# A change to a kernel

A Trainium2 kernel in raw Bass. Each change is traced through the code before it is run; then its result is given, and at the end why.

## The inputs

From the reference program:

~~~python
kernel_name = 'mk_conv_seq_d2_conv_nchw192_r2_618e9b'
~~~

The reference program's inputs, by name, type and shape:

~~~text
x: float32 [4, 96, 32, 32]
L0_conv_gamma: float32 [96]
L0_conv_beta: float32 [96]
L0_conv_W_in: float32 [96, 384]
L0_conv_conv_w: float32 [192, 4]
L0_conv_conv_b: float32 [192]
L0_conv_W_xproj: float32 [192, 38]
L0_conv_W_dt: float32 [6, 192]
L0_conv_b_dt: float32 [192]
L0_conv_A_log: float32 [192, 16]
L0_conv_D: float32 [192]
L0_conv_W_out: float32 [192, 96]
L1_conv_bn_gamma: float32 [96]
L1_conv_bn_beta: float32 [96]
L1_conv_qkv_w: float32 [288, 96]
L1_conv_qkv_b: float32 [288]
L1_conv_dm_w: float32 [49, 32, 7, 7]
L1_conv_dm_b: float32 [49]
L1_conv_rel_bias: float32 [49, 6]
L1_conv_proj_w: float32 [96, 96]
L1_conv_proj_b: float32 [96]
L1_conv_c1_w: float32 [384, 96]
L1_conv_c1_b: float32 [384]
L1_conv_c2_w: float32 [96, 384]
L1_conv_c2_b: float32 [96]
~~~

## The kernel

This version passes the check below. Parts that the changes do not touch are left out, as marked.

~~~python
from contextlib import ExitStack
import concourse.bass as bass
from concourse import mybir
import numpy as np
F32 = mybir.dt.float32
BF16 = mybir.dt.bfloat16
ALU = mybir.AluOpType
ACT = mybir.ActivationFunctionType
AX = mybir.AxisListType
B, C, H, W = 4, 96, 32, 32
L = H * W
HALF = L // 2
E_IN, N_ST, RANK, TAPS = 192, 16, 6, 4
PAD = TAPS - 1
E_LO, E_HI = 128, E_IN - 128
PAIR_ROWS = E_HI
LN_EPS = 1e-5
A_RING, H_RING, HC_RING, C_RING, SUM_LAG = 3, 3, 4, 4, 3
ROWS = 3 * 2 * N_ST + RANK
LOADS = [4, 7, 12, 8]
HEADS, HD, WIN = 6, 16, 7
K2 = WIN * WIN
R = WIN // 2
HP = H + 2 * R
V_ROW = HD * HP
# ... lines 26 to 39 stand in the diff
def cols(th, n=HALF):
    return slice(th * n, (th + 1) * n)
TILE_ORDER = [("L", 0, 0), ("L", 1, 0), ("H", 0, 0), ("L", 0, 1), ("L", 1, 1), ("H", 0, 1),
              ("L", 2, 0), ("H", 1, 0), ("L", 3, 0), ("L", 2, 1), ("H", 1, 1), ("L", 3, 1)]
# ... lines 44 to 70 left out
DONE_AT = {p[1:]: p[0] + STEPS.get(p[1], 1) for p in PLAN}
CONVS = [j[1] for j in JOBS if j[0] == "conv" and j[2] == 0]
SEQS = [j[1:3] for j in JOBS if j[0] == "xp" and j[3] == 0]
# ... lines 74 to 80 left out
def tile_seqs(t):
    kind, i, d = TILE_ORDER[t]
# ... lines 83 to 85 left out
def mamba(nc, t, x1, c_d):
    with ExitStack() as ctx:
        def sb(name, shape, dt=F32):
            return ctx.enter_context(nc.sbuf_tensor(name, shape, dt))
        def ps(name, shape):
            return ctx.enter_context(nc.psum_tensor(name, shape, F32))
        def sem(name):
            return ctx.enter_context(nc.semaphore(name))
# ... lines 94 to 102 left out
        ident = sb("ident", [128, 128])
# ... lines 104 to 125 left out
        loaded = [sem(f"loaded{i}") for i in range(4)]
        set_up = sem("set_up")
        a_exp = sem("a_exp")
        job_done = sem("job_done")
        left_act = sem("left_act")
        left_dve = sem("left_dve")
# ... lines 132 to 158 left out
        def bank(*job):
            return f_ps[:, J(*job) % 2, :]
        def left(eng, n):
            same = [j for j in JOBS[:n] if (j[0] == "out") == (JOBS[n - 1][0] == "out")]
            eng.wait_ge(left_dve if JOBS[n - 1][0] == "out" else left_act, len(same))
# ... lines 164 to 168 left out
        def _(sp):
            def both(column, name):
# ... lines 171 to 191 left out
            for k in range(UNITS):
# ... lines 193 to 198 left out
                kind, i, d = TILE_ORDER[tile]
# ... lines 200 to 210 left out
        def _(pe):
            def free(n):
                if n > 2:
                    left(pe, n - 2)
# ... lines 215 to 224 left out
            def conv_job(tile, th, j):
                kind, i, d = TILE_ORDER[tile]
# ... lines 227 to 231 left out
                if kind == "L":
                    mm = pe.matmul(out, w_taps[:, j, 0:E_LO], xn[:, i, s:s + HALF], start=(j == 0),
                                   stop=(j == TAPS - 1))
                else:
                    for part in range(2):
                        mm = pe.matmul(out[E_HI * part:E_HI * part + E_HI, :], w_taps[:, j, E_LO:E_IN],
# ... lines 238 to 240 left out
            def xp_job(b, d, th, part):
                out = bank("xp", b, d, th)[0:ROWS, :]
                low, high = tile_of("L", b, d), tile_of("H", b // 2, d)
# ... lines 244 to 247 left out
                else:
                    pe.wait_ge(xr_ready, CONVS.index(high) + 1)
                    rows = tile_rows(high, b)
                    pe.matmul(out, w_x[rows, 1, :], xr_of(high)[rows, cols(th)], start=False,
                              stop=True).then_inc(job_done, 1)
            def dt_job(tile, th):
# ... lines 254 to 256 left out
                for b, d in tile_seqs(tile):
                    left(pe, J("xp", b, d, 1))
                    w = w_dt[rank, 0:E_LO] if kind_of(tile) == 0 else w_dt[rank, E_LO:E_IN]
                    mm = pe.matmul(bank("dt", tile, th)[tile_rows(tile, b), :], w,
# ... lines 261 to 360 left out
        def _(act):
# ... lines 362 to 410 left out
                        act.wait_ge(spread, N_ST * (tile_of("H", 0, d) + 1))
# ... lines 412 to 443 left out
            def front(k):
                for at, name, *job in PLAN:
                    done = DONE_AT[(name, *job)]
# ... lines 447 to 528 left out
        def rest(engine, eng, i):
            b, d = SEQS[i]
            slot = seq_slot(b, d)
# ... lines 532 to 535 left out
        def lowest(engine, eng, i):
            slot = seq_slot(*SEQS[i])
# ... lines 538 to 554 left out
        def dt_times_x(engine, eng, tile):
            eng.wait_ge(soft, 5 * tile + 4)
            eng.wait_ge(xr_ready, CONVS.index(tile) + 1)
            engine.tensor_tensor(u[:, tile % 2, :], dt[:, tile % 2, :], xr_of(tile), ALU.mult).then_inc(soft, 1)
        @block.gpsimd
        def _(pool):
            def skip(g):
                f, r = group_tiles(g)
                pool.wait_ge(soft, 5 * (r + 1))
                nc.gpsimd.tensor_tensor(xr_of(f), xr_of(f), xr_of(r), ALU.add).then_inc(skip_sum, 1)
            def front(k):
                for at, name, *job in PLAN:
                    done = DONE_AT[(name, *job)]
# ... lines 568 to 587 left out
            def read_out(k):
# ... lines 589 to 592 left out
                nc.gpsimd.tensor_tensor(hc[:, k % HC_RING, :], h[:, k % H_RING, :], c_rep[:, k % C_RING, :],
                                        ALU.mult).then_inc(hc_done, 1)
# ... lines 595 to 598 left out
        def _(dve):
            def add_out(g, b, th):
                dve.wait_ge(job_done, J("out", g, b, th))
                nc.vector.scalar_tensor_tensor(out=x1[:, b, cols(th)], in0=bank("out", g, b, th)[0:C, :], scalar=0.5,
                                               in1=x1[:, b, cols(th)], op0=ALU.mult, op1=ALU.add)\
                    .then_inc(left_dve, 1)
            def gate(g):
                f, r = group_tiles(g)
                kind = kind_of(f)
                dve.wait_ge(summed, N_ST * (r + 1))
                dve.wait_ge(skip_sum, g + 1)
                nc.vector.scalar_tensor_tensor(out=y_ps[:, :], in0=xr_of(f), scalar=d_skip[:, kind:kind + 1],
                                               in1=y_ps[:, :], op0=ALU.mult, op1=ALU.add).then_inc(y_skip, 1)
                dve.wait_ge(y_skip, g + 1)
                dve.wait_ge(z_ready, g + 1)
                nc.vector.tensor_tensor(y[:, g % 3, :], y_ps[:, :], z[:, :], ALU.mult).then_inc(gated, 1)
# ... lines 615 to 621 left out
            def scan(k):
# ... lines 623 to 627 left out
                nc.vector.tensor_tensor_scan(
                    scan_order(h[:, k % H_RING, :], d), scan_order(a[:, k % A_RING, :], d),
                    scan_order(bu[:, k % 2, :], d), 0.0, ALU.mult, ALU.add).then_inc(scanned, 1)
# ... lines 631 to 641 left out
            dve.wait_ge(loaded[1], 16 * LOADS[1])
# ... lines 643 to 649 left out
            dve.wait_ge(loaded[2], 16 * LOADS[2])
# ... lines 651 to 653 left out
            nc.vector.tensor_scalar(a_neg[:, :, :], a_neg[:, :, :], -1.0, None, ALU.mult).then_inc(set_up, 1)
# ... lines 655 to 661 left out
            dve.wait_ge(loaded[3], 16 * LOADS[3])
# ... lines 663 to 665 left out
                front(k)
            gate(5)
            for _, *job in LAST:
# ... lines 669 to 675 stand in the diff
        def ps(name, shape):
            return ctx.enter_context(nc.psum_tensor(name, shape, F32))
        def sem(name):
            return ctx.enter_context(nc.semaphore(name))
        qkv_w = sb("qkv_w", [C, 3 * C])
        qkv_s = sb("qkv_s", [C, 3 * C])
        qkv_b = sb("qkv_b", [128, 3])
        qkv_bias = sb("qkv_bias", [128, 3])
        qkv_scale = sb("qkv_scale", [128, 3])
        bn = sb("bn", [C, 3])
# ... lines 686 to 727 stand in the diff
        sides = sem("sides")
        v_stored = [sem(f"v_stored{b}") for b in range(B)]
        at_in = [sem(f"at_in{i}") for i in range(2)]
# ... lines 731 to 735 left out
        pv = sem("pv")
        pp = sem("pp")
        normed = sem("normed")
        o_stored = sem("o_stored")
        o_in = sem("o_in")
# ... lines 741 to 761 stand in the diff
        def by_dve(name):
            return name[0] == "bias" or name[0] == "mlp" and name[2] not in range(2, 8)
# ... lines 764 to 861 stand in the diff
                if job > G_BANKS:
# ... lines 863 to 868 stand in the diff
                m, th = i // 2, i % 2
                w = (slice(0, 128), slice(128, 192), slice(192, 288))[m]
# ... lines 871 to 887 stand in the diff
                free(n)
                if i < 2:
                    if i == 0:
                        pe.wait_ge(o_in, 16 * (b + 1))
                    pe.matmul(bank(n)[0:C, :], proj_w[:, :], o[:, cols(i)], start=True, stop=True)\
                        .then_inc(job_done, 1)
                elif i < 8:
                    m, th = (i - 2) % 3, (i - 2) // 3
                    left(pe, ("mlp", b, th))
                    pe.matmul(bank(n)[:, :], c1_w[:, 128 * m:128 * m + 128], x1[:, b, cols(th)], start=True,
                              stop=True).then_inc(job_done, 1)
                else:
                    th = i - 8
                    left(pe, ("mlp", b, 4 + 3 * th))
                    for m in range(3):
                        mm = pe.matmul(bank(n)[0:C, :], c2_w[:, m, :], up[:, m, cols(th)], start=(m == 0),
                                       stop=(m == 2))
# ... lines 905 to 923 stand in the diff
        @block.scalar
        def _(act):
            def qkv(b, i):
# ... lines 927 to 960 stand in the diff
                act.wait_ge(exped, j + 1)
                if j:
                    act.wait_ge(pv, row_start(j - 1, DVE_ROWS[j - 1] - 1) + 1)
                nc.scalar.activation(e_rows(0, DVE_ROWS[j]), at[:, j % 2, 0:WIN * DVE_ROWS[j], :], ACT.Copy)\
                    .then_inc(e_copied, 1)
            def mlp(b):
                for i in range(2, 8):
                    n = JOB["mlp", b, i]
                    m, th = (i - 2) % 3, (i - 2) // 3
                    act.wait_ge(job_done, n)
                    nc.scalar.activation(up[:, m, cols(th)], g_ps[:, n % G_BANKS, :], ACT.Gelu,
# ... lines 972 to 1016 stand in the diff
                for n, dy in enumerate(range(DVE_ROWS[j], WIN)):
                    base = pp_before(j) + max(5 * n - 1, 0)
                    if n == 0 and j:
# ... lines 1020 to 1031 stand in the diff
            for n in range(2 * B):
                nc.vector.bn_stats(bn_stats[:, n, :], x1[:, n // 2, cols(n % 2)]).then_inc(bn_step, 1)
            dve.wait_ge(bn_step, 2 * B)
# ... lines 1035 to 1037 left out
            dve.wait_ge(loaded[0], 16 * L1_LOADS[0])
            dve.wait_ge(bn_step, BN_VAR + 2)
            nc.vector.tensor_tensor(bn_scale[:, :], bn_scale[:, :], bn[:, 0:1], ALU.mult).then_inc(bn_step, 1)
            dve.wait_ge(bn_step, BN_VAR + 3)
            nc.vector.tensor_tensor(bn_shift[:, :], bn_mv[:, 0:1], bn_scale[:, :], ALU.mult).then_inc(bn_step, 1)
# ... lines 1043 to 1056 stand in the diff
                dve.wait_ge(job_done, n)
                if i >= 8:
                    left(dve, ("mlp", b, i - 8))
                nc.vector.scalar_tensor_tensor(out=x1[:, b, cols(i % 2)], in0=g_ps[0:C, n % G_BANKS, :],
# ... lines 1061 to 1067 stand in the diff
                    .then_inc(soft, 1)
# ... lines 1069 to 1074 stand in the diff
                    .then_inc(soft, 1)
                dve.wait_ge(soft, 3 * j + 2)
                nc.vector.reciprocal(den[:, 1, :], den[:, 0, :]).then_inc(soft, 1)
# ... lines 1078 to 1116 stand in the diff
def constants():
    center = np.stack([np.eye(C) - 1.0 / C, np.full((C, C), 1.0 / C)], 1)
    q_scale = np.ones((128, 3))
    q_scale[:, 0:2] = np.tile(np.repeat([HD ** -0.5, 1.0], HD), 4)[:, None]
    return {"center": center, "ident": np.eye(128), "pick": np.tile(np.eye(2 * N_ST, N_ST), (3, 1)),
            "qkv_scale": q_scale}
def kernel(**inputs):
# ... lines 1124 to 1126 left out
    def col(v):
        return v.reshape(-1, 1)
    order = [s * C + hd * HD + c for hd in range(HEADS) for s in range(2) for c in range(HD)] + \
        list(range(2 * C, 3 * C))
    xp_order = 3 * list(range(RANK, RANK + 2 * N_ST)) + list(range(RANK))
    arrays = {
        "x": g["x"].reshape(B, C, L), "gamma": col(g["gamma"]), "beta": col(g["beta"]), "W_in": g["W_in"],
        "conv_w": g["conv_w"].T.reshape(1, TAPS * E_IN), "conv_b": col(g["conv_b"]), "W_xproj": g["W_xproj"][:, xp_order],
        "W_dt": g["W_dt"], "b_dt": col(g["b_dt"]), "D": col(g["D"]), "W_out": g["W_out"],
# ... lines 1136 to 1142 stand in the diff
    }
    arrays.update({k: v.astype(np.float32) for k, v in constants().items()})
    nc = _bacc.Bacc("TRN2", target_bir_lowering=False, num_devices=1)
    t, feed = {}, {}
    for name, v in arrays.items():
        v = np.ascontiguousarray(v)
        feed[f"in_{name}"] = v
        t[name] = nc.dram_tensor(f"in_{name}", v.shape, F32, kind="ExternalInput").ap()
# ... lines 1151 to 1154 left out
~~~

## The check

Each version is built for the chip and then run in the instruction-level simulator with its race detector on. The run must end, and the outputs must be finite and agree with the reference within bounds. A version can fail by a data race, a semaphore race, a deadlock, NaN or inf, wrong values, a read of memory that it has not written, or a refusal by the build. The simulator fills memory that was never written with NaN and refuses most reads of bytes that still belong to an earlier tile. The race detector takes semaphore waits and drains, with what follows from them, as order. Queue order serves between TensorE's matmuls and transposes, except in the row-tile case below; on another engine it does not order a compute instruction's write after an earlier compute instruction's read, whatever the distance. It also counts as data races, when nothing orders them, two engines on one PSUM bank and 32-partition quadrant, reads included; two matmuls from different row tiles of one tiling mode into one bank and quadrant; and two Pool instructions in which different Q7 cores both read or both write the same 16 partitions, the cores being counted from each operand's start partition. A wait on an engine's compute instruction covers its earlier compute instructions. Most reads of SBUF or PSUM bytes last written under another tensor's name are refused, padding included.

## Change 1, to the kernel above

~~~diff
--- before.py
+++ after.py
@@ -26,14 +26,16 @@
 IMAGES = B * HEADS
 PAIRS = IMAGES // 2
 TILES = IMAGES // 4
-X4_ROWS = H + 4
-X4_RING = 6
+HH = HP // 2
+X4_RING = 4
 G_BANKS = 2
 BN_EPS = 1e-5
 BN_VAR, BN_DONE = 2 * B + 1, 2 * B + 7
-L1_LOADS = [7, 12]
+L1_LOADS = [7, 13]
 DVE_ROWS = (4, 4, 4, 4, 4, 4)
-DVE_MLP = {(4, 7): ((0, 0),), (5, 0): ((0, 8),), (5, 1): ((1, 0),), (5, 2): ((1, 8),), (5, 3): ((2, 0),), (5, 7): ((2, 8),)}
+DVE_MLP = {(4, 0): ((0, 0),), (4, 1): ((0, 8),), (4, 2): ((1, 0),), (4, 3): ((1, 8),), (5, 2): ((2, 0),),
+           (5, 3): ((2, 8),)}
+EXP_AFTER = (1, 3, 6, 8, 10)
 LAST_TILE = [(HEADS * b + HEADS - 1) // 4 for b in range(B)]
 def scan_order(ap, direction):
     return ap if direction == 0 else ap[:, ::-1]
@@ -669,7 +671,7 @@
                 add_out(*job)
             left(dve, len(JOBS))
 def attention(nc, t, x1, scratch):
-    scores_d, v_d, o_d = scratch
+    scores_d, v_d, o_d, qk_d = scratch
     with ExitStack() as ctx:
         def sb(name, shape, dt=F32):
             return ctx.enter_context(nc.sbuf_tensor(name, shape, dt))
@@ -686,42 +688,49 @@
         bn_stats = sb("bn_stats", [C, 2 * B, nc.vector.BN_STATS_DIM])
         bn_mv = sb("bn_mv", [C, nc.vector.BN_AGGR_DIM])
         bn_scale, bn_shift = sb("bn_scale", [C, 1]), sb("bn_shift", [C, 1])
-        w_up = sb("w_up", [128, WIN, 64])
-        w_low = sb("w_low", [96, WIN, 64])
+        w_even = sb("w_even", [128, WIN, 64])
+        w_odd = sb("w_odd", [128, WIN, 64])
+        w_both = sb("w_both", [128, WIN, 64])
+        eye = sb("eye", [128, 128])
         rel = sb("rel", [128, HEADS // 2])
         dm_b = sb("dm_b", [128, 1])
         proj_w, proj_b = sb("proj_w", [C, C]), sb("proj_b", [C, 1])
         c1_w, c1_b = sb("c1_w", [C, 4 * C]), sb("c1_b", [128, 3])
         c2_w, c2_b = sb("c2_w", [128, 3, C]), sb("c2_b", [C, 1])
-        qk = sb("qk", [128, 2, 2, HP, HP])
+        qk = sb("qk", [128, 2, 4, HH, HP])
         v = sb("v", [C, 2, H, HP])
-        zeros = sb("zeros", [IMAGES, R * V_ROW])
-        x4 = sb("x4", [128, X4_RING, X4_ROWS, HP])
-        sc = sb("sc", [128, 2, L])
+        x4 = sb("x4", [128, X4_RING, 3, H // 2, HP])
+        sc = sb("sc", [128, 2, 3, HALF])
         at = sb("at", [128, 2, K2, W])
         den = sb("den", [128, 2, W])
         vw = sb("vw", [128, 2, WIN, HD, HP])
         prod_v = sb("prod_v", [128, WIN, HD, W])
         prod_p = sb("prod_p", [128, WIN, HD, W])
+        zeros = prod_p[0:IMAGES].rearrange("p k c x -> p (k c x)")[:, 0:R * V_ROW]
         acc_p = sb("acc_p", [128, HD, W])
         o_t = sb("o_t", [128, HD, W])
         o = sb("o", [C, L])
         up = sb("up", [128, 3, L])
         sc_ps = ps("sc_ps", [128, 2, HALF])
-        e_ps = ps("e_ps", [128, 3 * HALF])
-        acc_ps = ps("acc_ps", [128, HALF])
-        mx = e_ps[:, 3 * HALF - W:]
-        acc_v = acc_ps.rearrange("p (c x) -> p c x", x=W)
+        e_ps = ps("e_ps", [128, 2 * HALF])
+        acc_ps = ps("acc_ps", [128, 2 * HALF])
         g_ps = ps("g_ps", [128, G_BANKS, HALF])
+        mx = e_ps[:, 2 * HALF - W:]
+        acc_v = acc_ps.rearrange("p (k c x) -> p k c x", k=2, x=W)
         loaded = [sem(f"l1_loaded{i}") for i in range(2)]
         padded = sem("padded")
         zeroed = sem("zeroed")
         bn_step = sem("bn_step")
         rel_ready = sem("rel_ready")
+        w_ready = sem("w_ready")
         job_done = sem("g_done")
         left_act = sem("left_act")
         left_dve = sem("left_dve")
-        x4_in = [sem(f"x4_in{i}") for i in range(X4_RING // 2)]
+        differed = sem("differed")
+        odd_stored = [sem(f"odd_stored{m}") for m in range(2)]
+        dif_stored = [sem(f"dif_stored{m}") for m in range(2)]
+        odd_in = [sem(f"odd_in{i}") for i in range(2)]
+        dif_in = [sem(f"dif_in{i}") for i in range(2)]
         scored = sem("scored")
         sc_out = sem("sc_out")
         sc_stored = [sem(f"sc_stored{i}") for i in range(2)]
@@ -741,21 +750,17 @@
         out_s = sem("out_stored")
         block = ctx.enter_context(nc.Block())
         def pv_before(j):
-            return sum(8 * n for n in DVE_ROWS[:j])
+            return sum(5 * n + 2 for n in DVE_ROWS[:j])
         def row_start(j, r):
-            return pv_before(j) + max(8 * r - 1, 0)
+            return pv_before(j) + 5 * r
+        def pp_before(j):
+            return sum(5 * (WIN - n) - 1 for n in DVE_ROWS[:j])
         def e_rows(lo, hi):
             return e_ps[:, WIN * W * lo:WIN * W * hi].rearrange("p (k x) -> p k x", x=W)
-        def pp_before(j):
-            return sum(5 * (WIN - n) - 1 for n in DVE_ROWS[:j])
         def job_list():
-            seq = [("bias", m) for m in range(3)]
-            for b in range(B):
-                if b == 0:
-                    seq += [("qkv", 0, i) for i in range(6)]
-                for p in range(3 * b, 3 * b + 3):
-                    if p == 3 * b and b + 1 < B:
-                        seq += [("qkv", b + 1, i) for i in range(6)]
+            seq = [("bias", 0), ("qkv", 0, 0), ("qkv", 0, 1), ("bias", 1), ("qkv", 0, 2), ("qkv", 0, 3), ("bias", 2),
+                   ("qkv", 0, 4), ("qkv", 0, 5)]
+            seq += [("qkv", b, i) for b in range(1, B) for i in range(6)]
             seq += [("mlp", b, i) for b in range(B) for i in range(10)]
             return {name: n + 1 for n, name in enumerate(seq)}
         JOB = job_list()
@@ -764,98 +769,124 @@
         def left(eng, name):
             mine = [n for n in JOB if by_dve(n) == by_dve(name)]
             eng.wait_ge(left_dve if by_dve(name) else left_act, mine.index(name) + 1)
+        def load_odd(eng, image):
+            b, hd = divmod(image, HEADS)
+            p, slot = image // 2, image % X4_RING
+            eng.wait_ge(odd_stored[hd // 4], 16 * (b + 1))
+            src = qk_d[image, 0, 0]
+            eng.dma_start(x4[:, slot, 0, :, :].rearrange("p y x -> p (y x)"),
+                          bass.AP(src.tensor, src.offset, [[HP, 4], [3 * HH * HP, 2 * HD], [1, H // 2 * HP]]))\
+                .then_inc(odd_in[p % 2], 16)
+        def load_dif(eng, image):
+            b, hd = divmod(image, HEADS)
+            p, slot = image // 2, image % X4_RING
+            eng.wait_ge(dif_stored[hd // 4], 16 * (b + 1))
+            for plane, taps in ((1, 4), (2, 3)):
+                src = qk_d[image, 0, plane]
+                eng.dma_start(x4[0:32 * taps, slot, plane, :, :].rearrange("p y x -> p (y x)"),
+                              bass.AP(src.tensor, src.offset, [[HP, taps], [3 * HH * HP, 2 * HD], [1, H // 2 * HP]]))\
+                    .then_inc(dif_in[p % 2], 16)
         @block.sync
         def _(sp):
             first = [(qkv_w[:, :], t["qkv_w"]), (qkv_b[:, 0:1], t["qkv_b"][0:128]),
                      (qkv_b[0:64, 1:2], t["qkv_b"][128:192]), (qkv_b[0:C, 2:3], t["qkv_b"][192:288]),
                      (qkv_scale[:, :], t["qkv_scale"]), (bn[:, 0:1], t["bn_gamma"]), (bn[:, 1:2], t["bn_beta"])]
-            second = [(w_up[:, :, 0:K2], t["dm_w"][0:128]), (w_low[:, :, 0:K2], t["dm_w"][128:224])]
+            second = [(w_even[:, :, 0:K2], t["dm_w"][0:128]), (w_odd[0:96, :, 0:K2], t["dm_w"][128:224]),
+                      (eye[:, :], t["ident"])]
             for i in range(2):
                 rows = slice(64 * i, 64 * i + K2)
                 second += [(rel[rows, :], t["rel_bias"][:, i::2]), (dm_b[rows, :], t["dm_b"])]
-            second += [(proj_w[:, :], t["proj_w"]), (proj_b[:, :], t["proj_b"]), (c1_w[:, :], t["c1_w"]),
-                       (c1_b[:, :], t["c1_b"]), (c2_w[:, :, :], t["c2_w"]), (c2_b[:, :], t["c2_b"])]
-            assert [len(first), len(second)] == L1_LOADS
-            with nc.allow_non_contiguous_dma(reason="small weights"):
-                for loads, done in zip((first, second), loaded):
-                    for dst, src in loads:
-                        sp.dma_start(dst, src).then_inc(done, 16)
-                    if loads is first:
-                        sp.wait_ge(padded, 1)
-            sp.wait_ge(zeroed, 2)
-            for side in (0, R + H):
-                sp.dma_start(v_d[:, side:side + R].rearrange("i r c x -> i (r c x)"), zeros[:, :])\
-                    .then_inc(sides, 16)
-            def put_x4(p):
-                b = p // 3
-                if p % 3 != 1:
-                    left(sp, ("qkv", b, 1 if p % 3 == 0 else 3))
-                if p >= X4_RING // 2:
-                    sp.wait_ge(scored, 2 * (p - X4_RING // 2) + 2)
-                for i in range(2):
-                    hd = 2 * (p % 3) + i
-                    for j in range(4):
-                        rows = X4_ROWS if j < 3 else H
-                        sp.dma_start(x4[32 * j:32 * j + 32, (2 * p + i) % X4_RING, 0:rows, :],
-                                     qk[32 * (hd % 4):32 * (hd % 4) + 32, hd // 4, b % 2, j:j + rows, :])\
-                            .then_inc(x4_in[p % (X4_RING // 2)], 16)
+            third = [(proj_w[:, :], t["proj_w"]), (proj_b[:, :], t["proj_b"]), (c1_w[:, :], t["c1_w"]),
+                     (c1_b[:, :], t["c1_b"]), (c2_w[:, :, :], t["c2_w"]), (c2_b[:, :], t["c2_b"])]
+            assert [len(first), len(second) + len(third)] == L1_LOADS
+            def store_odd(b, m):
+                heads = (4, 2)[m]
+                left(sp, ("qkv", b, 2 * m + 1))
+                sp.dma_start(qk_d[HEADS * b + 4 * m:HEADS * b + 4 * m + heads, :, 0].rearrange("i c n -> (i c) n"),
+                             qk[0:32 * heads, m, 0, :, :].rearrange("p y x -> p (y x)"))\
+                    .then_inc(odd_stored[m], 16)
+            def store_dif(b, m):
+                heads = (4, 2)[m]
+                sp.wait_ge(differed, 2 * (2 * b + m) + 2)
+                sp.dma_start(qk_d[HEADS * b + 4 * m:HEADS * b + 4 * m + heads, :, 1:].rearrange("i c s n -> (i c) s n"),
+                             qk[0:32 * heads, m, 2:4, :, :].rearrange("p s y x -> p s (y x)"))\
+                    .then_inc(dif_stored[m], 16)
             def store_v(b):
                 left(sp, ("qkv", b, 5))
                 for hd in range(HEADS):
                     sp.dma_start(v_d[HEADS * b + hd, R:R + H].rearrange("y c x -> c y x"),
                                  v[HD * hd:HD * hd + HD, b % 2, :, :]).then_inc(v_stored[b], 16)
             def load_tile(j):
-                for i in range(2):
-                    sp.wait_ge(sc_stored[i], 32 * (j + 1))
                 if j >= 2:
                     sp.wait_ge(pv, pv_before(j - 1))
                     sp.wait_ge(pp, pp_before(j - 1))
+                for i in range(2):
+                    sp.wait_ge(sc_stored[i], 32 * (j + 1))
                 for i in range(4):
-                    sp.dma_start(at[32 * i:32 * i + 32, j % 2, :, :],
-                                 scores_d[4 * j + i].rearrange("k (y x) -> y k x", x=W)).then_inc(at_in[j % 2], 16)
+                    src = scores_d[4 * j + i]
+                    for e in range(2):
+                        sp.dma_start(at[32 * i + 16 * e:32 * i + 16 * e + 16, j % 2, :, :],
+                                     src[:, e].rearrange("k (r x) -> r k x", x=W)).then_inc(at_in[j % 2], 16)
                 sp.wait_ge(sides, 32)
                 for b in range(4 * j // HEADS, (4 * j + 3) // HEADS + 1):
                     sp.wait_ge(v_stored[b], 16 * HEADS)
                 for i in range(4):
                     src = v_d[4 * j + i]
-                    win = bass.AP(src.tensor, src.offset, [[V_ROW, H], [1, WIN * V_ROW]])
+                    win = bass.AP(src.tensor, src.offset, [[V_ROW, 2], [2 * V_ROW, H // 2], [1, WIN * V_ROW]])
                     sp.dma_start(vw[32 * i:32 * i + 32, j % 2].rearrange("p r c x -> p (r c x)"), win)\
                         .then_inc(vw_in[j % 2], 16)
             def store_o(j):
                 sp.wait_ge(normed, j + 1)
                 for i in range(4):
-                    sp.dma_start(o_d[4 * j + i].rearrange("c (y x) -> y c x", x=W), o_t[32 * i:32 * i + 32, :, :])\
-                        .then_inc(o_stored, 16)
+                    for e in range(2):
+                        sp.dma_start(o_d[4 * j + i].rearrange("c (r e x) -> e r c x", e=2, x=W)[e],
+                                     o_t[32 * i + 16 * e:32 * i + 16 * e + 16, :, :]).then_inc(o_stored, 16)
             def load_o(b):
-                sp.wait_ge(o_stored, 64 * ((HEADS * b + HEADS - 1) // 4 + 1))
+                sp.wait_ge(o_stored, 128 * (LAST_TILE[b] + 1))
                 if b:
                     sp.wait_ge(job_done, JOB["mlp", b - 1, 1])
                 sp.dma_start(o[:, :], o_d[HEADS * b:HEADS * (b + 1)].rearrange("i c n -> (i c) n")).then_inc(o_in, 16)
-            put_x4(0)
-            put_x4(1)
+            with nc.allow_non_contiguous_dma(reason="small weights"):
+                for dst, src in first:
+                    sp.dma_start(dst, src).then_inc(loaded[0], 16)
+                sp.wait_ge(padded, 1)
+                for dst, src in second:
+                    sp.dma_start(dst, src).then_inc(loaded[1], 16)
+            sp.wait_ge(zeroed, 1)
+            store_odd(0, 0)
+            load_odd(sp, 0)
+            store_dif(0, 0)
+            load_odd(sp, 2)
+            load_dif(sp, 0)
+            load_dif(sp, 2)
+            with nc.allow_non_contiguous_dma(reason="small weights"):
+                for dst, src in third:
+                    sp.dma_start(dst, src).then_inc(loaded[1], 16)
+            store_odd(0, 1)
+            store_dif(0, 1)
+            sp.wait_ge(zeroed, 3)
+            for side in (0, R + H):
+                sp.dma_start(v_d[:, side:side + R].rearrange("i r c x -> i (r c x)"), zeros).then_inc(sides, 16)
             store_v(0)
-            put_x4(2)
-            for p in range(PAIRS):
-                if p + 3 < PAIRS:
-                    put_x4(p + 3)
-                if p % 3 == 0 and p // 3 + 1 < B:
-                    store_v(p // 3 + 1)
-                if p % 2:
-                    load_tile(p // 2)
-                if p % 2 == 0 and p >= 4:
-                    store_o(p // 2 - 2)
-                    if p // 2 - 2 == LAST_TILE[0]:
-                        load_o(0)
-            load_o(1)
-            for j in range(TILES - 2, TILES):
+            for b in range(1, B):
+                for m in range(2):
+                    store_odd(b, m)
+                    store_dif(b, m)
+                store_v(b)
+                if b < 3:
+                    load_tile(b - 1)
+            for j in range(TILES):
                 store_o(j)
-                load_o(LAST_TILE.index(j))
+                if j in LAST_TILE:
+                    load_o(LAST_TILE.index(j))
+                if j + 2 < TILES:
+                    load_tile(j + 2)
             for b in range(B):
                 for th in range(2):
                     left(sp, ("mlp", b, 8 + th))
                     sp.dma_start(t["out"][b][:, cols(th)], x1[:, b, cols(th)]).then_inc(out_s, 16)
             sp.wait_ge(out_s, 32 * B)
-            sp.wait_ge(o_stored, 16 * IMAGES)
+            sp.wait_ge(o_stored, 32 * IMAGES)
         @block.tensor
         def _(pe):
             def free(job):
@@ -863,6 +894,12 @@
                     left(pe, list(JOB)[job - G_BANKS - 1])
             def bank(job):
                 return g_ps[:, job % G_BANKS, :]
+            def bias(m):
+                n = JOB["bias", m]
+                free(n)
+                w = (slice(0, 128), slice(128, 192), slice(192, 288))[m]
+                pe.matmul(bank(n)[0:w.stop - w.start, 0:1], qkv_w[:, w], bn_shift[:, :], start=True,
+                          stop=True).then_inc(job_done, 1)
             def qkv(b, i):
                 n = JOB["qkv", b, i]
                 free(n)
@@ -871,17 +908,22 @@
                 pe.matmul(bank(n)[0:w.stop - w.start, :], qkv_s[:, w], x1[:, b, cols(th)], start=True,
                           stop=True).then_inc(job_done, 1)
             def score(p):
-                pe.wait_ge(x4_in[p % 3], 16 * 8 * (p // 3 + 1))
-                for th in range(2):
-                    if p >= 1:
-                        pe.wait_ge(sc_out, 2 * (p - 1) + th + 1)
+                both, even, odd = 3 * p, 3 * p + 1, 3 * p + 2
+                for n, w, rows, plane in ((both, w_both, 128, 0), (even, w_even, 128, 1), (odd, w_odd, 96, 2)):
+                    if n == both:
+                        pe.wait_ge(odd_in[p % 2], 32 * (p // 2 + 1))
+                    if n == even:
+                        pe.wait_ge(dif_in[p % 2], 64 * (p // 2 + 1))
+                    if n >= 2:
+                        pe.wait_ge(sc_out, n - 1)
                     for dx in range(WIN):
-                        for w, rows, y0 in ((w_up, 128, 0), (w_low, 96, 4)):
-                            for i in range(2):
-                                y = 16 * th + y0
-                                mm = pe.matmul(sc_ps[64 * i:64 * i + 64, th, :], w[:, dx, :],
-                                               x4[0:rows, (2 * p + i) % X4_RING, y:y + 16, dx:dx + W],
-                                               start=(dx == 0 and y0 == 0), stop=(dx == WIN - 1 and y0 == 4))
+                        for i in range(2):
+                            mm = pe.matmul(sc_ps[64 * i:64 * i + 64, n % 2, :], w[0:rows, dx, :],
+                                           x4[0:rows, (2 * p + i) % X4_RING, plane, :, dx:dx + W],
+                                           start=(dx == 0), stop=(n == both and dx == WIN - 1))
+                    if n != both:
+                        pe.wait_ge(sc_out, both + 1)
+                        mm = pe.matmul(sc_ps[:, n % 2, :], eye[:, :], sc[:, p % 2, 2, :], start=False, stop=True)
                     mm.then_inc(scored, 1)
             def mlp(b, i):
                 n = JOB["mlp", b, i]
@@ -905,19 +947,18 @@
                     mm.then_inc(job_done, 1)
             pe.wait_ge(loaded[0], 16 * L1_LOADS[0])
             pe.wait_ge(bn_step, BN_DONE)
-            for m, w in enumerate((slice(0, 128), slice(128, 192), slice(192, 288))):
-                n = JOB["bias", m]
-                free(n)
-                pe.matmul(bank(n)[0:w.stop - w.start, 0:1], qkv_w[:, w], bn_shift[:, :], start=True,
-                          stop=True).then_inc(job_done, 1)
-            for i in range(6):
-                qkv(0, i)
-            pe.wait_ge(loaded[1], 16 * L1_LOADS[1])
+            for m in range(3):
+                bias(m)
+                for i in range(2):
+                    qkv(0, 2 * m + i)
+            pe.wait_ge(loaded[1], 16 * 7)
+            pe.wait_ge(w_ready, 1)
             for p in range(PAIRS):
                 score(p)
-                if p % 3 == 0 and p // 3 + 1 < B:
+                if p + 1 < B:
                     for i in range(6):
-                        qkv(p // 3 + 1, i)
+                        qkv(p + 1, i)
+            pe.wait_ge(loaded[1], 16 * L1_LOADS[1])
             for b in range(B):
                 for i in range(10):
                     mlp(b, i)
@@ -927,34 +968,44 @@
                 n = JOB["qkv", b, i]
                 m, th = i // 2, i % 2
                 act.wait_ge(job_done, n)
-                y0 = 16 * th
                 rows = (128, 64, C)[m]
-                src = g_ps[0:rows, n % G_BANKS, :].rearrange("p (y x) -> p y x", x=W)
+                src = g_ps[0:rows, n % G_BANKS, :]
                 if m < 2:
-                    if b >= 2 and i == 0:
-                        for s in x4_in:
-                            act.wait_ge(s, 16 * 8 * (b - 1))
-                    dst = qk[0:rows, m, b % 2, R + y0:R + y0 + 16, R:R + W]
+                    if b and th == 0:
+                        act.wait_ge(odd_stored[m], 16 * b)
+                        act.wait_ge(differed, 2 * (2 * b - 2 + m) + 2)
+                    at0 = qk[0:rows, m, 0, 8 * th + 1, R:R + W]
+                    dst = bass.AP(at0.tensor, at0.offset, [list(at0.ap[0]), [HH * HP + HP, 2], [HP, 8], [1, W]])
+                    src = src.rearrange("p (t u x) -> p u t x", u=2, x=W)
                 else:
                     if b >= 2 and th == 0:
                         act.wait_ge(v_stored[b - 2], 16 * HEADS)
-                    dst = v[:, b % 2, y0:y0 + 16, R:R + W]
+                    dst = v[:, b % 2, 16 * th:16 * th + 16, R:R + W]
+                    src = src.rearrange("p (y x) -> p y x", x=W)
                 nc.scalar.activation(dst, src, ACT.Identity, bias=qkv_bias[0:rows, m:m + 1],
                                      scale=qkv_scale[0:rows, m:m + 1]).then_inc(left_act, 1)
             def store_scores(p):
                 if p == 0:
                     act.wait_ge(rel_ready, 1)
-                for th in range(2):
-                    act.wait_ge(scored, 2 * p + th + 1)
-                    if p >= 2 and th == 0:
+                for q, plane in enumerate((2, 0, 1)):
+                    act.wait_ge(scored, 3 * p + q + 1)
+                    if p >= 2 and q == 0:
                         act.wait_ge(sc_stored[p % 2], 32 * (p // 2))
-                    nc.scalar.activation(sc[:, p % 2, cols(th)], sc_ps[:, th, :], ACT.Identity,
-                                         bias=rel[:, p % 3:p % 3 + 1]).then_inc(sc_out, 1)
-                    if p % 2 == 0 and p and th == 0:
-                        exps(p // 2 - 1)
-                act.wait_ge(sc_out, 2 * p + 2)
+                    if q == 0:
+                        nc.scalar.activation(sc[:, p % 2, plane, :], sc_ps[:, (3 * p + q) % 2, :], ACT.Identity,
+                                             bias=rel[:, p % 3:p % 3 + 1]).then_inc(sc_out, 1)
+                    else:
+                        nc.scalar.activation(sc[:, p % 2, plane, :], sc_ps[:, (3 * p + q) % 2, :], ACT.Copy)\
+                            .then_inc(sc_out, 1)
+                act.wait_ge(sc_out, 3 * p + 3)
                 for i in range(2):
-                    act.dma_start(scores_d[2 * p + i], sc[64 * i:64 * i + K2, p % 2, :]).then_inc(sc_stored[p % 2], 16)
+                    act.dma_start(scores_d[2 * p + i], sc[64 * i:64 * i + K2, p % 2, 0:2, :])\
+                        .then_inc(sc_stored[p % 2], 16)
+            def load_x4(p):
+                for i in range(2):
+                    load_odd(act, 2 * p + i)
+                for i in range(2):
+                    load_dif(act, 2 * p + i)
             def exps(j):
                 act.wait_ge(less, j + 1)
                 nc.scalar.activation(at[:, j % 2], at[:, j % 2], ACT.Exp).then_inc(exped, 1)
@@ -972,45 +1023,54 @@
                                          bias=c1_b[:, m:m + 1]).then_inc(left_act, 1)
             act.wait_ge(bn_step, BN_VAR)
             nc.scalar.activation(bn_scale[:, :], bn_mv[:, 1:2], ACT.Sqrt, bias=bn[:, 2:3]).then_inc(bn_step, 1)
-            act.wait_ge(left_dve, 3)
             act.wait_ge(zeroed, 1)
-            for i in range(6):
-                qkv(0, i)
+            for m in range(3):
+                act.wait_ge(left_dve, m + 1)
+                if m == 2:
+                    act.wait_ge(zeroed, 2)
+                for i in range(2):
+                    qkv(0, 2 * m + i)
+                if m == 0:
+                    load_odd(act, 1)
+                    load_odd(act, 3)
+                    load_dif(act, 1)
+                    load_dif(act, 3)
             for p in range(PAIRS):
                 store_scores(p)
-                if p % 3 == 0 and p // 3 + 1 < B:
+                if p + 2 < PAIRS:
+                    load_x4(p + 2)
+                if p + 1 < B:
                     for i in range(6):
-                        qkv(p // 3 + 1, i)
-            exps(TILES - 1)
+                        qkv(p + 1, i)
+                if p in EXP_AFTER:
+                    exps(EXP_AFTER.index(p))
             for b in range(B):
+                if b == B - 1:
+                    exps(TILES - 1)
                 mlp(b)
-        def product(engine, j, dy, e, prod):
+        def product(engine, j, dy, lo, hi, e, prod):
             win = vw[:, j % 2, dy]
-            shifted = bass.AP(win.tensor, win.offset, [list(win.ap[0]), [1, WIN], [HP, HD], [1, W]])
-            return engine.tensor_tensor(prod[:, :, :, :], shifted,
-                                        e.unsqueeze(2).broadcast_to([128, WIN, HD, W]), ALU.mult)
-        def fold_p(pool, base, first):
-            for n, (lo, hi) in enumerate((((0, 3), (4, 7)), ((0, 2), (2, 4)))):
-                pool.wait_ge(pp, base + n)
-                nc.gpsimd.tensor_tensor(prod_p[:, lo[0]:lo[1]], prod_p[:, lo[0]:lo[1]], prod_p[:, hi[0]:hi[1]],
-                                        ALU.add).then_inc(pp, 1)
-            pool.wait_ge(pp, base + 2)
-            if first:
-                nc.gpsimd.tensor_tensor(acc_p[:, :, :], prod_p[:, 0], prod_p[:, 1], ALU.add).then_inc(pp, 1)
-                return
-            nc.gpsimd.tensor_tensor(prod_p[:, 0], prod_p[:, 0], prod_p[:, 1], ALU.add).then_inc(pp, 1)
-            pool.wait_ge(pp, base + 3)
-            nc.gpsimd.tensor_tensor(acc_p[:, :, :], acc_p[:, :, :], prod_p[:, 0], ALU.add).then_inc(pp, 1)
-        def sum_v(dve, base, first):
-            for n in range(1 if first else 0, WIN):
-                dve.wait_ge(pv, base + n - (1 if first else 0))
-                nc.vector.tensor_tensor(acc_v, prod_v[:, 0] if first and n == 1 else acc_v, prod_v[:, n],
-                                        ALU.add).then_inc(pv, 1)
+            shifted = bass.AP(win.tensor, win.offset + lo, [list(win.ap[0]), [1, hi - lo], [HP, HD], [1, W]])
+            return engine.tensor_tensor(prod, shifted, e[:, lo:hi].unsqueeze(2).broadcast_to([128, hi - lo, HD, W]),
+                                        ALU.mult)
         @block.gpsimd
         def _(pool):
-            nc.gpsimd.memset(qk[:, :, :, :, :], 0.0)
+            def fold(base, first):
+                for n, (lo, hi) in enumerate((((0, 3), (4, 7)), ((0, 2), (2, 4)))):
+                    pool.wait_ge(pp, base + n)
+                    nc.gpsimd.tensor_tensor(prod_p[:, lo[0]:lo[1]], prod_p[:, lo[0]:lo[1]], prod_p[:, hi[0]:hi[1]],
+                                            ALU.add).then_inc(pp, 1)
+                pool.wait_ge(pp, base + 2)
+                if first:
+                    nc.gpsimd.tensor_tensor(acc_p[:, :, :], prod_p[:, 0], prod_p[:, 1], ALU.add).then_inc(pp, 1)
+                    return
+                nc.gpsimd.tensor_tensor(prod_p[:, 0], prod_p[:, 0], prod_p[:, 1], ALU.add).then_inc(pp, 1)
+                pool.wait_ge(pp, base + 3)
+                nc.gpsimd.tensor_tensor(acc_p[:, :, :], acc_p[:, :, :], prod_p[:, 0], ALU.add).then_inc(pp, 1)
+            nc.gpsimd.memset(qk[:, :, :, :, :], 0.0).then_inc(zeroed, 1)
             nc.gpsimd.memset(v[:, :, :, :], 0.0).then_inc(zeroed, 1)
-            nc.gpsimd.memset(zeros[:, :], 0.0).then_inc(zeroed, 1)
+            nc.gpsimd.memset(zeros, 0.0).then_inc(zeroed, 1)
+            pool.wait_ge(sides, 32)
             for j in range(TILES):
                 pool.wait_ge(exped, j + 1)
                 pool.wait_ge(vw_in[j % 2], 64 * (j // 2 + 1))
@@ -1020,12 +1080,13 @@
                         pool.wait_ge(normed, j)
                     if base:
                         pool.wait_ge(pp, base)
-                    product(nc.gpsimd, j, dy, at[:, j % 2, WIN * dy:WIN * dy + WIN, :], prod_p).then_inc(pp, 1)
-                    fold_p(pool, base + 1, n == 0)
+                    product(nc.gpsimd, j, dy, 0, WIN, at[:, j % 2, WIN * dy:WIN * dy + WIN, :],
+                            prod_p[:, :, :, :]).then_inc(pp, 1)
+                    fold(base + 1, n == 0)
         @block.vector
         def _(dve):
-            nc.vector.memset(w_up[:, :, :], 0.0)
-            nc.vector.memset(w_low[:, :, :], 0.0)
+            nc.vector.memset(w_even[:, :, :], 0.0)
+            nc.vector.memset(w_odd[:, :, :], 0.0)
             nc.vector.memset(rel[:, :], 0.0)
             nc.vector.memset(dm_b[:, :], 0.0)
             nc.vector.memset(bn[:, 2:3], BN_EPS).then_inc(padded, 1)
@@ -1043,14 +1104,21 @@
             dve.wait_ge(bn_step, BN_VAR + 4)
             nc.vector.tensor_tensor(bn_shift[:, :], bn[:, 1:2], bn_shift[:, :], ALU.subtract).then_inc(bn_step, 1)
             nc.vector.tensor_scalar(qkv_s[:, :], qkv_w[:, :], bn_scale[:, 0:1], None, ALU.mult).then_inc(bn_step, 1)
-            for m, rows in enumerate((128, 64, C)):
-                n = JOB["bias", m]
+            def bias(m):
+                rows, n = (128, 64, C)[m], JOB["bias", m]
                 dve.wait_ge(job_done, n)
                 nc.vector.scalar_tensor_tensor(out=qkv_bias[0:rows, m:m + 1], in0=g_ps[0:rows, n % G_BANKS, 0:1],
                                                scalar=qkv_b[0:rows, m:m + 1], in1=qkv_scale[0:rows, m:m + 1],
                                                op0=ALU.add, op1=ALU.mult).then_inc(left_dve, 1)
-            dve.wait_ge(loaded[1], 16 * L1_LOADS[1])
-            nc.vector.tensor_scalar(rel[:, :], rel[:, :], dm_b[:, 0:1], None, ALU.add).then_inc(rel_ready, 1)
+            def differences(b, m):
+                rows = (128, 64)[m]
+                odd, even = qk[0:rows, m, 0], qk[0:rows, m, 1]
+                left(dve, ("qkv", b, 2 * m + 1))
+                if b:
+                    dve.wait_ge(dif_stored[m], 16 * b)
+                nc.vector.tensor_tensor(qk[0:rows, m, 2], even, odd, ALU.subtract).then_inc(differed, 1)
+                nc.vector.tensor_tensor(qk[0:rows, m, 3, 0:HH - 1], even[:, 1:], odd[:, 0:HH - 1], ALU.subtract)\
+                    .then_inc(differed, 1)
             def mlp_out(b, i):
                 n = JOB["mlp", b, i]
                 bias = proj_b if i < 2 else c2_b
@@ -1061,7 +1129,7 @@
                                                scalar=bias[:, 0:1], in1=x1[:, b, cols(i % 2)],
                                                op0=ALU.add, op1=ALU.add).then_inc(left_dve, 1)
             def maximum(j):
-                dve.wait_ge(at_in[j % 2], 64 * (j // 2 + 1))
+                dve.wait_ge(at_in[j % 2], 128 * (j // 2 + 1))
                 if j:
                     dve.wait_ge(less, j)
                 nc.vector.tensor_reduce(mx, at[:, j % 2].rearrange("p k x -> p x k"), AX.X, ALU.max)\
@@ -1069,6 +1137,24 @@
                 dve.wait_ge(soft, 3 * j + 1)
                 nc.vector.tensor_tensor(at[:, j % 2], at[:, j % 2], mx.unsqueeze(1).broadcast_to([128, K2, W]),
                                         ALU.subtract).then_inc(less, 1)
+            def row(j, dy):
+                base = row_start(j, dy)
+                if base:
+                    dve.wait_ge(pv, base)
+                e = e_rows(dy, dy + 1)
+                if dy == 0:
+                    product(nc.vector, j, dy, 0, 2, e, acc_v).then_inc(pv, 1)
+                    product(nc.vector, j, dy, 2, WIN, e, prod_v[:, 2:]).then_inc(pv, 1)
+                    n = 2
+                else:
+                    product(nc.vector, j, dy, 0, WIN, e, prod_v[:, :, :, :]).then_inc(pv, 1)
+                    n = 1
+                for k in range(2 * n - 2, WIN - 1, 2):
+                    dve.wait_ge(pv, base + n)
+                    nc.vector.tensor_tensor(acc_v, acc_v, prod_v[:, k:k + 2], ALU.add).then_inc(pv, 1)
+                    n += 1
+                dve.wait_ge(pv, base + n)
+                nc.vector.tensor_tensor(acc_v[:, 0], acc_v[:, 0], prod_v[:, WIN - 1], ALU.add).then_inc(pv, 1)
             def tile(j):
                 dve.wait_ge(exped, j + 1)
                 nc.vector.tensor_reduce(den[:, 0, :], at[:, j % 2].rearrange("p k x -> p x k"), AX.X, ALU.add)\
@@ -1078,39 +1164,49 @@
                 dve.wait_ge(vw_in[j % 2], 64 * (j // 2 + 1))
                 dve.wait_ge(e_copied, j + 1)
                 for dy in range(DVE_ROWS[j]):
-                    base = row_start(j, dy)
+                    if dy == DVE_ROWS[j] - 1 and j + 1 < TILES:
+                        maximum(j + 1)
                     for m, i in DVE_MLP.get((j, dy), ()):
                         mlp_out(m, i)
                         mlp_out(m, i + 1)
-                    if base:
-                        dve.wait_ge(pv, base)
-                    product(nc.vector, j, dy, e_rows(dy, dy + 1), prod_v).then_inc(pv, 1)
-                    sum_v(dve, base + 1, dy == 0)
-                base = pv_before(j + 1) - 1
+                    row(j, dy)
+                base = row_start(j, DVE_ROWS[j])
                 dve.wait_ge(pv, base)
+                nc.vector.tensor_tensor(acc_v[:, 0], acc_v[:, 0], acc_v[:, 1], ALU.add).then_inc(pv, 1)
+                dve.wait_ge(pv, base + 1)
                 dve.wait_ge(pp, pp_before(j + 1))
-                nc.vector.tensor_tensor(acc_v, acc_v, acc_p[:, :, :], ALU.add).then_inc(pv, 1)
-                dve.wait_ge(pv, base + 1)
+                nc.vector.tensor_tensor(acc_v[:, 0], acc_v[:, 0], acc_p[:, :, :], ALU.add).then_inc(pv, 1)
+                dve.wait_ge(pv, base + 2)
                 dve.wait_ge(soft, 3 * j + 3)
                 if j:
-                    dve.wait_ge(o_stored, 64 * j)
-                nc.vector.tensor_tensor(o_t[:, :, :], acc_v,
+                    dve.wait_ge(o_stored, 128 * j)
+                nc.vector.tensor_tensor(o_t[:, :, :], acc_v[:, 0],
                                         den[:, 1, :].unsqueeze(1).broadcast_to([128, HD, W]),
                                         ALU.mult).then_inc(normed, 1)
+            bias(0)
+            dve.wait_ge(zeroed, 1)
+            differences(0, 0)
+            bias(1)
+            bias(2)
+            dve.wait_ge(loaded[1], 16 * 7)
+            nc.vector.tensor_tensor(w_both[:, :, :], w_even[:, :, :], w_odd[:, :, :], ALU.add).then_inc(w_ready, 1)
+            nc.vector.tensor_scalar(rel[:, :], rel[:, :], dm_b[:, 0:1], None, ALU.add).then_inc(rel_ready, 1)
+            differences(0, 1)
+            for b in range(1, B - 1):
+                for m in range(2):
+                    differences(b, m)
             maximum(0)
+            for m in range(2):
+                differences(B - 1, m)
             for j in range(TILES):
                 tile(j)
-                for m, i in DVE_MLP.get((j, WIN), ()):
-                    mlp_out(m, i)
-                    mlp_out(m, i + 1)
-                if j + 1 < TILES:
-                    maximum(j + 1)
             for i in (0, 1, 8, 9):
                 mlp_out(B - 1, i)
 def program(nc, t):
-    scratch = (nc.dram_tensor("scores_d", (IMAGES, K2, L), F32, kind="Internal").ap(),
+    scratch = (nc.dram_tensor("scores_d", (IMAGES, K2, 2, HALF), F32, kind="Internal").ap(),
                nc.dram_tensor("v_d", (IMAGES, HP, HD, HP), F32, kind="Internal").ap(),
-               nc.dram_tensor("o_d", (IMAGES, HD, L), F32, kind="Internal").ap())
+               nc.dram_tensor("o_d", (IMAGES, HD, L), F32, kind="Internal").ap(),
+               nc.dram_tensor("qk_d", (IMAGES, 2 * HD, 3, HH * HP), F32, kind="Internal").ap())
     with nc.sbuf_tensor("x1", [C, B, L], F32) as x1:
         mamba(nc, t, x1, nc.dram_tensor("c_d", (2 * B, N_ST, L), F32, kind="Internal").ap())
         attention(nc, t, x1, scratch)
@@ -1136,7 +1232,7 @@
         "A_log": g["A_log"],
         "bn_gamma": col(g["bn_gamma"]), "bn_beta": col(g["bn_beta"]),
         "qkv_w": g["qkv_w"][order].T, "qkv_b": col(g["qkv_b"][order]),
-        "dm_w": g["dm_w"].transpose(2, 1, 3, 0).reshape(WIN * 2 * HD, WIN, K2), "dm_b": col(g["dm_b"]),
+        "dm_w": g["dm_w"].transpose(2, 1, 3, 0)[[0, 2, 4, 6, 1, 3, 5]].reshape(WIN * 2 * HD, WIN, K2), "dm_b": col(g["dm_b"]),
         "rel_bias": g["rel_bias"], "proj_w": g["proj_w"].T, "proj_b": col(g["proj_b"]),
         "c1_w": g["c1_w"].T, "c1_b": g["c1_b"].reshape(3, 128).T,
         "c2_w": g["c2_w"].T.reshape(3, 128, C).transpose(1, 0, 2), "c2_b": col(g["c2_b"]),
~~~

### Trace

1. Hunks in order.
- Constants: X4_ROWS goes and HH = 19 comes; X4_RING goes 6 to 4; L1_LOADS becomes [7, 13]; DVE_MLP changes and EXP_AFTER comes.
- Tensors: `w_even`, `w_odd`, `w_both`, `eye`; reshaped `qk`, `x4`, `sc`; `zeros` becomes a view of `prod_p`; `e_ps` shrinks to 2 banks and `acc_ps` grows to 2.
- Semaphores: `w_ready`, `differed`, `odd_stored`, `dif_stored`, `odd_in`, `dif_in` replace `x4_in`.
- Job list: bias and qkv jobs interleave.
- Sync: loads split into first, second and third; stores to and loads from the new `qk_d`; tiles in even/odd row order.
- TensorE: three score planes per pair, plus an `eye` matmul for each of the last two.
- ScalarE: plane evacuation and part of the loads.
- Pool: three `zeroed` increments, wait on `sides`.
- VectorE: `differences`, `row`, moved `maximum`, wait on 16 * 7 of `loaded[1]`.
- Program: DRAM shapes; `dm_w` rows reordered.

2. Space. PSUM: sc 2, e 2, acc 2, g 2 banks, 8 in all, which just fits. SBUF bytes per partition: x4 from 6*36*38*4 = 32832 to 4*3*16*38*4 = 29184; qk stays at 23104; sc +4096; `w_both` and `eye` +2304; zeros -7296. The sum falls.

3. Does every byte of `qk_d` that is loaded get written first? Plane rows are 19*38. A load reads 16 rows from tap offset 0 to 3, so rows 0 to 18. Difference plane 3 is computed for rows 0 to 17; row 18 is in the memset of `qk`, and three taps reach only row 17. `x4` plane 2 is filled to partition 96 and the matmul uses `w[0:96]`. `w_odd` rows 96 to 127 come from the memset, so the `w_both` addition reads written bytes. Closed.

4. Is the `zeros` view safe? It takes 3*16*38 = 1824 of 3584 elements over 24 partitions, is written by Pool, signalled by `zeroed` 3, and read by two DMAs after `sp.wait_ge(zeroed, 3)`. Pool then has `pool.wait_ge(sides, 32)` before reusing `prod_p`. That line closes the overwrite.

5. Score banks. p = 0: n = 0 goes to bank 0, n = 1 to bank 1, n = 2 to bank 0 after `sc_out` 1. For p = 1, n = 3 goes to bank 1 after `sc_out` 2. At p = 11, n = 35 goes to bank 1 after 34. ScalarE evacuates bank (3p + q) % 2 after `scored` 3p + q + 1, so the pairing agrees. The `eye` matmul reads `sc` plane 2 after `sc_out` 3p + 1, the increment of the plane 2 copy. It accumulates over all 128 partitions, each started at dx = 0 by i = 0 and i = 1, whose zero regions lie in different quadrants. Sound.

6. Could the start-up chain lock? Bias 0 is job 1, qkv(0,0) and qkv(0,1) are jobs 2 and 3, bias 1 is job 4. ScalarE copies jobs 2 and 3 after `left_dve` 1 and `zeroed` 1, then blocks in `load_odd(act, 1)` on `odd_stored[0]`. Sync issues that store after `left(sp, ("qkv", 0, 1))`, already met. `load_dif(act, 1)` needs `differed` 2, which VectorE gives after bias(0) only. No cycle arises.

7. `e_ps`: rows use columns 0 to 895 and `mx` 992 to 1023, one bank shared. `maximum(j + 1)` runs before row 3 of tile j; ScalarE's copy for j + 1 waits for `exped`, hence for `less` j + 2, and for `pv` at `row_start(j, 3) + 1`, the last product reading `e_ps`. VectorE reads the new rows only after `e_copied`. Order holds.

8. Reused DMA counters. `odd_in[0]` takes images 0 and 1 for p = 0, total 32; images 4 and 5 for p = 2 are issued after `store_scores(0)`, which follows TensorE's wait for 32. `dif_in` counts 4 DMAs, 64, the same way. `o_stored`: VectorE waits for 128 * j before `normed` j + 1 lets `store_o(j)` issue. No overlap there.

9. `loaded[1]`. `second` has w_even, w_odd and eye, plus 2 * 2 loads of rel and dm_b: 7. `third` has 6. The sum, 13, agrees with L1_LOADS. All thirteen run `.then_inc(loaded[1], 16)`. Two engines wait for part of it: `pe.wait_ge(loaded[1], 16 * 7)` and `dve.wait_ge(loaded[1], 16 * 7)`. Can an increment of a third load help reach 112 while a second load is in flight?

10. Follow Sync between the groups: `zeroed` 1; `store_odd(0, 0)` waits for `left_act`; `load_odd(sp, 0)` waits for `odd_stored[0]` 16; `store_dif(0, 0)` waits for `differed` 2; the remaining loads wait for `odd_stored[0]` and `dif_stored[0]`. Then come the third loads. Sync itself never waits on `loaded[1]` in this stretch.

11. Could one of those waits carry the second group's arrival from another engine? `differed` 2 comes from `differences(0, 0)`, placed on VectorE after bias(0) and `zeroed`, ahead of `dve.wait_ge(loaded[1], 16 * 7)`. `left_act` 2 needs qkv(0,0) and qkv(0,1), which TensorE runs before its own `loaded[1]` wait. ScalarE has no `loaded[1]` wait before then. `padded` precedes the second group. Nothing in the chain waits on `loaded[1]`.

12. Does the common queue order them? The Trainium skill's DMA page says DMAs of one issuing engine do not complete in FIFO order, and that when two in flight share one semaphore a wait can pass on the later one's increments before the earlier has landed. So 112 can be met by, say, six second loads and `proj_w`. The wait does not name a fixed set of increments. VectorE's reads of `w_even`, `w_odd`, `rel` and `dm_b`, and TensorE's of `eye`, stand behind it.

13. Weighing. Layout, PSUM rotation, start-up order and the other DMA counters hold where printed. The partial wait on `loaded[1]` is a fault of structure, present on every schedule and met at VectorE's early wait before any score is formed. The ambiguous wait is met before the reads that stand behind it, so a semaphore race is the expected first report.

Verdict before the run: it fails with a semaphore race (chance of passing: 8 in 100).

### Result

The version was refused by the build.

~~~text
AssertionError: tensor_tensor: in0 and in1 cannot both be in PSUM; an instruction reads at most one non-scalar input from PSUM (copy one to SBUF first)
  line 1212, in program: attention(nc, t, x1, scratch)
  line 1086, in attention: @block.vector
  line 1202, in _: tile(j)
  line 1175, in tile: nc.vector.tensor_tensor(acc_v[:, 0], acc_v[:, 0], acc_v[:, 1], ALU.add).then_inc(pv, 1)
~~~

## Trying a fix

The message names line 1175 in `tile`: `tensor_tensor(acc_v[:, 0], acc_v[:, 0], acc_v[:, 1], ALU.add)`. `acc_v` views `acc_ps`, so both inputs are PSUM; the change split it in two halves. A repair needs one SBUF input: adding `acc_v[:, 1]` into `acc_p` keeps both `pv` steps. The other printed adds have at most one.
Three hidden faults are mended too. Step 12: `third` shares `loaded[1]`, so it gets its own semaphore. At j = 2 `load_o(1)` waits for job ("mlp", 0, 1) ahead of `load_tile(4)`, while `exps(4)` needs that tile before `store_scores(11)`, and TensorE needs `sc_out` 34 before any mlp. `mlp(2)` on ScalarE needs `mlp_out(2, 0)`, which follows `exped` 6, yet `exps(5)` comes after `mlp(2)`.

~~~diff
--- before.py
+++ after.py
@@ -32,5 +32,5 @@
 BN_EPS = 1e-5
 BN_VAR, BN_DONE = 2 * B + 1, 2 * B + 7
-L1_LOADS = [7, 13]
+L1_LOADS = [7, 7, 6]
 DVE_ROWS = (4, 4, 4, 4, 4, 4)
 DVE_MLP = {(4, 0): ((0, 0),), (4, 1): ((0, 8),), (4, 2): ((1, 0),), (4, 3): ((1, 8),), (5, 2): ((2, 0),),
@@ -718,5 +718,5 @@
         mx = e_ps[:, 2 * HALF - W:]
         acc_v = acc_ps.rearrange("p (k c x) -> p k c x", k=2, x=W)
-        loaded = [sem(f"l1_loaded{i}") for i in range(2)]
+        loaded = [sem(f"l1_loaded{i}") for i in range(3)]
         padded = sem("padded")
         zeroed = sem("zeroed")
@@ -799,5 +799,5 @@
             third = [(proj_w[:, :], t["proj_w"]), (proj_b[:, :], t["proj_b"]), (c1_w[:, :], t["c1_w"]),
                      (c1_b[:, :], t["c1_b"]), (c2_w[:, :, :], t["c2_w"]), (c2_b[:, :], t["c2_b"])]
-            assert [len(first), len(second) + len(third)] == L1_LOADS
+            assert [len(first), len(second), len(third)] == L1_LOADS
             def store_odd(b, m):
                 heads = (4, 2)[m]
@@ -862,5 +862,5 @@
             with nc.allow_non_contiguous_dma(reason="small weights"):
                 for dst, src in third:
-                    sp.dma_start(dst, src).then_inc(loaded[1], 16)
+                    sp.dma_start(dst, src).then_inc(loaded[2], 16)
             store_odd(0, 1)
             store_dif(0, 1)
@@ -878,8 +878,8 @@
             for j in range(TILES):
                 store_o(j)
+                if j + 2 < TILES:
+                    load_tile(j + 2)
                 if j in LAST_TILE:
                     load_o(LAST_TILE.index(j))
-                if j + 2 < TILES:
-                    load_tile(j + 2)
             for b in range(B):
                 for th in range(2):
@@ -959,5 +959,5 @@
                     for i in range(6):
                         qkv(p + 1, i)
-            pe.wait_ge(loaded[1], 16 * L1_LOADS[1])
+            pe.wait_ge(loaded[2], 16 * L1_LOADS[2])
             for b in range(B):
                 for i in range(10):
@@ -1046,5 +1046,5 @@
                     exps(EXP_AFTER.index(p))
             for b in range(B):
-                if b == B - 1:
+                if b == B - 2:
                     exps(TILES - 1)
                 mlp(b)
@@ -1173,7 +1173,7 @@
                 base = row_start(j, DVE_ROWS[j])
                 dve.wait_ge(pv, base)
-                nc.vector.tensor_tensor(acc_v[:, 0], acc_v[:, 0], acc_v[:, 1], ALU.add).then_inc(pv, 1)
+                dve.wait_ge(pp, pp_before(j + 1))
+                nc.vector.tensor_tensor(acc_p[:, :, :], acc_v[:, 1], acc_p[:, :, :], ALU.add).then_inc(pv, 1)
                 dve.wait_ge(pv, base + 1)
-                dve.wait_ge(pp, pp_before(j + 1))
                 nc.vector.tensor_tensor(acc_v[:, 0], acc_v[:, 0], acc_p[:, :, :], ALU.add).then_inc(pv, 1)
                 dve.wait_ge(pv, base + 2)
~~~

Each add now has one PSUM input. VectorE writes `acc_p` after the last `pp` of the tile, and Pool rewrites it only after `normed`. The 112 on `loaded[1]` counts exactly seven loads, and 96 on `loaded[2]` counts six. Tile 4 loads before `load_o(1)`, and `exps(5)` needs only tile 4, whose mlp jobs belong to images 0 and 1. The risk is another race or wait cycle that the build refusal hid, above all in left-out lines. Chance of passing: 72 in 100.

The patched version passed the check.

The run confirms the patched version in the simulator; it was not run on a chip. The patch cures the refused fold for the check, but that fold no longer overlaps Pool's last sums. Copying `acc_v[:, 1]` to SBUF first would keep the overlap, at one more `pv` step. The other three mends were not tested alone. The forecast's "images 0 and 1" are batch entries: `mlp(b)` runs over `range(B)`. Its "only tile 4" leaves out that `exps(5)` also needs `load_tile(5)`, since `maximum(5)` reads that tile; Sync issues this load after `load_o(1)`, whose wait for job ("mlp", 0, 1) does not need `exps(5)`.

## Why change 1 failed

The Trainium skill's PSUM page allows a VectorE instruction at most one tensor input from PSUM. Before the change `acc_v` was one piece, and every printed add that read it paired it with `prod_v` or `acc_p`, both in SBUF.

The code shows three more faults, which no run reported. An increment that a wait does not count, but that could meet it in place of a counted one, is safe only if it is ordered after the wait or after the increments that the wait counted. The third group's were ordered after neither; before the change each wait on a group counted all of it.

An in-order instruction stream must also not wait for something that another stream can give only after a later instruction of the first. Before the change `load_o(1)` stood after the whole pair loop, and `exps(TILES - 1)` before every `mlp(b)`, so neither of the two later cycles could close.

On a chip. The build refuses this version, so no program exists and nothing reaches a chip.

The trace in hindsight. Step 8 used the `o_stored` wait at the end of `tile(j)`, but no step read the fold a few lines above it. Steps 1 and 2 noted and counted the 2 banks of `acc_ps`, yet no operand of the new fold was traced to its memory. Reading `acc_v = acc_ps.rearrange(...)` beside the fold would have shown two PSUM inputs.

Step 13 named a simulator fault as the first report, while a refusal by the build comes before any run. Steps 9 to 12 found a real ambiguity by the code and the ordering rule, but the failing version never ran, so no message confirms it. The patched version counts the third group on `loaded[2]`.

Step 6 looked for a cycle only at start-up. The same walk carried to the end, through Sync's last tile loop, `EXP_AFTER` and `DVE_MLP`, meets both later wait cycles. The byte, bank and DMA counts in steps 2, 5, 8 and 9 recount correctly.

To carry over. When a change splits a PSUM accumulator into parts and adds a step to fold them together, trace both tensor inputs of each new VectorE instruction back to `sb` or `ps`: at most one may be in PSUM. When it also moves waits between loops, walk every engine's order to the last iteration, not only through start-up.
